# A change to a kernel

A Trainium2 kernel in raw Bass. Each change is traced through the code before it is run; then its result is given, and at the end why.

## The inputs

From the reference program:

~~~python
kernel_name = 'mk_early_fusion_d2_tok_img256_r4_02622d'
~~~

The reference program's inputs, by name, type and shape:

~~~text
x: float32 [8, 3, 64, 64]
txt: float32 [8, 77, 64]
L0_tok_ln1_g: float32 [192]
L0_tok_ln1_b: float32 [192]
L0_tok_W1: float32 [192, 64]
L0_tok_b1: float32 [64]
L0_tok_ln2_g: float32 [64]
L0_tok_ln2_b: float32 [64]
L0_tok_Wp1: float32 [64, 64]
L0_tok_bp1: float32 [64]
L0_tok_lnp_g: float32 [64]
L0_tok_lnp_b: float32 [64]
L0_tok_Wp2: float32 [64, 64]
L0_tok_bp2: float32 [64]
L0_attn_ln_g: float32 [64]
L0_attn_ln_b: float32 [64]
L0_attn_w_qkv: float32 [64, 768]
L0_attn_w_out: float32 [256, 64]
L0_attn_b_out: float32 [64]
L0_attn_res_kernel: float32 [8, 1, 33, 1]
L0_ffn_Wr: float32 [64, 8]
L0_ffn_br: float32 [8]
L0_ffn_ln_g: float32 [8, 64]
L0_ffn_ln_b: float32 [8, 64]
L0_ffn_W1: float32 [8, 64, 256]
L0_ffn_b1: float32 [8, 256]
L0_ffn_W2: float32 [8, 256, 64]
L0_ffn_b2: float32 [8, 64]
L1_attn_e: float32 [4, 512, 64]
L1_attn_p: float32 [512, 64]
L1_attn_ln_scale: float32 [64]
L1_attn_W_q: float32 [8, 64, 64]
L1_attn_W_k: float32 [8, 64, 64]
L1_attn_W_v: float32 [8, 64, 64]
L1_attn_W_o: float32 [64, 512]
L1_attn_gamma: float32 [1, 8, 1, 1]
L1_ffn_sW1: float32 [64, 64]
L1_ffn_sb1: float32 [64]
L1_ffn_sW2: float32 [64, 128]
L1_ffn_sb2: float32 [128]
L1_ffn_sW3: float32 [128, 64]
L1_ffn_sb3: float32 [64]
L1_ffn_eW1: float32 [4, 64, 128]
L1_ffn_eb1: float32 [4, 128]
L1_ffn_eW2: float32 [4, 128, 64]
L1_ffn_eb2: float32 [4, 64]
L1_ffn_eW3: float32 [4, 64, 64]
L1_ffn_eb3: float32 [4, 64]
L1_ffn_gW: float32 [64, 4]
L1_ffn_gb: float32 [4]
~~~

## The kernel

This version passes the check below. Parts that the changes do not touch are left out, as marked.

~~~python
from contextlib import ExitStack
import numpy as np
import concourse.bass as bass
from concourse import mybir
F32 = mybir.dt.float32
F32R = mybir.dt.float32r
ALU = mybir.AluOpType
ACT = mybir.ActivationFunctionType
AX = mybir.AxisListType
B = 8
D = 64
NI = 64
NX = 77
COPIES = 3
N = COPIES * NI + NX
LM = 128
PAD = -N % LM
GRP = (N + PAD) // LM
ZL = PAD // GRP
NL = LM - ZL + 1
U = NI + NX + 1
UT = U // 2
KP = 96
UL = U + KP
H = 8
DH = 32
SC = DH ** -0.5
TAPS = 33
HALO = TAPS // 2
T0W = (COPIES - 1) * NI + UT + HALO
T1C = (COPIES - 1) * NI + UT - HALO
CW = 304
NP = 270
TT = 90
NT = 3
SW = NL + DH
ITERS = 6
# ... lines 38 to 42 left out
ROOT = float(np.sqrt(ZL))
SIG = 11.0 / 16.0
N_S = -3.5 * SIG
S_D = 27.0 / 32.0
# ... lines 47 to 50 left out
def shape_constants():
    c = np.zeros((128, C_W), np.float32)
    c[:, C_ID:C_ID + 128] = np.eye(128)
    c[:D, C_CEN:C_CEN + D] = np.eye(D) - 1.0 / D
# ... lines 55 to 61 left out
    c[:, C_IOTA:C_IOTA + 8] = np.arange(8)
# ... lines 63 to 67 left out
    c[:NI, C_KW] = COPIES
    c[:D, C_II:C_II + D] = np.eye(D)
    c[D:, C_II:C_II + D] = np.eye(D)
# ... lines 71 to 89 left out
def program(nc, xpatch, txt, w1, ln1, vec, mat, wide, const, taps, out):
    with ExitStack() as ctx:
# ... lines 92 to 94 left out
        def sem(name):
            if name not in sems:
                sems[name] = nc.alloc_semaphore(name=name)
            return sems[name]
# ... lines 99 to 102 left out
        PS = ctx.enter_context(nc.psum_tensor("PS", [128, 8, 512], F32))
# ... lines 104 to 117 left out
        SEL = sb("SEL", [128, E0 // 2 * 128], F32R)
        RC = sb("RC", [NL, 1])
        RCK = sb("RCK", [NL, 1])
        HT = sb("HT", [KP, B, NP])
# ... lines 122 to 134 stand in the diff
        def at(i, n, k):
            return i * n + (k + 1)
        def started(eng, names):
            for name in names:
# ... lines 139 to 160 left out
        def ln_pe(pe, tag, src, ready, chunks, width, norms=1):
# ... lines 162 to 164 left out
            for c in range(chunks):
                o = c % 2 * D
                last = nc.tensor.matmul(PS[o:o + D, c // 2, 0:width], CO[0:KP, C_CEN:C_CEN + D], src(c),
# ... lines 168 to 189 left out
        def ln_act(act, tag, chunks, width, twice):
# ... lines 191 to 202 left out
            for n in range(len(twice)):
                for p in range(chunks // 2):
                    k = slice(2 * p * len(firsts), 2 * (p + 1) * len(firsts))
                    m = 2 * len(firsts)
                    nc.scalar.copy(LSW[0:size, n, k, :], LST[0:size, n, k].unsqueeze(2).broadcast_to([size, m, D])
                                   ).then_inc(sem(tag + "_widened"), 1)
        def ln_dve(dve, tag, chunks, width, outs):
# ... lines 210 to 217 left out
            for n, dst in enumerate(outs):
                for p in range(pairs):
# ... lines 220 to 222 left out
                    for o in range(2):
                        half = slice(o * D, (o + 1) * D)
                        nc.vector.tensor_tensor(dst(2 * p + o), LCE[half, p, 0:width], PS[half, 4 + p, 0:width],
                                                ALU.mult).then_inc(sem(tag + "_done"), 1)
        def short_ln_pe(pe, tag, src, ready, chunks, width):
            pe.wait_ge(*ready)
            for c in range(chunks):
                o = c % 2 * D
                last = nc.tensor.matmul(PS[o:o + D, c // 2, 0:width], CO[0:KP, C_CEN:C_CEN + D], src(c),
# ... lines 232 to 249 left out
        def short_ln_dve(dve, tag, chunks, width, outs):
            k = len(outs)
            for n, dst in enumerate(outs):
                for p in range(chunks // 2):
# ... lines 254 to 257 left out
                    for o in range(2):
                        half = slice(o * D, (o + 1) * D)
                        nc.vector.tensor_tensor(dst(2 * p + o), PS[half, p, 0:width], LST[half, p, n, 0:width],
                                                ALU.mult).then_inc(sem(tag + "_done"), 1)
        S = ExitStack()
        def ts(name, shape, dt=F32):
            return S.enter_context(nc.sbuf_tensor(name, shape, dt))
# ... lines 265 to 271 left out
        TK = ts("TK", [KP, 512])
# ... lines 273 to 276 left out
        LSQ = ts("LSQ", [128, 2, 2 * U])
        LST = ts("LST", [128, 2, 2, 2 * U])
        TS = B * NI
# ... lines 280 to 283 left out
        with nc.Block() as block:
            @block.sync
            def _(sp):
# ... lines 287 to 295 left out
                sp.dma_start(HU[0:D, :, NI:NI + NX], txt.rearrange("f (b n) -> f b n", b=B)).then_inc(s_load, 16)
                sp.wait_ge(sem("toeplitz"), 16)
            @block.scalar
            def _(act):
# ... lines 300 to 303 left out
                act.dma_start(TP[:, :, :], taps.rearrange("u (h n) -> u h n", h=H)).then_inc(sem("toeplitz"), 16)
# ... lines 305 to 313 left out
                short_ln_act(act, "a", 4, 2 * U, [False, True])
                act.wait_ge(sem("wvo_mm"), 1)
                nc.scalar.mul(WVO[:, :, :], PS[:, 5, :].rearrange("p (h o) -> p h o", h=H),
                              VE[:, V_LS:V_LS + 1]).then_inc(sem("wvo"), 1)
                act.wait_ge(sem("pool_raw"), 2)
                nc.scalar.mul(XAP[0:D, :, U + 1:U + NL], XAP[0:D, :, U + 1:U + NL], 1.0 / GRP).then_inc(sem("pooled"), 1)
            @block.gpsimd
# ... lines 321 to 327 stand in the diff
                pool.wait_ge(sem("more_mats"), 16)
                pool.wait_ge(s_load, 16 * 7)
                nc.gpsimd.tensor_copy(SEL[:, :], CO[:, C_SEL:C_SEL + E0 // 2 * 128])
                for o in range(0, 2 * E0, 4):
                    nc.gpsimd.tensor_tensor(MF[:, o * 128:(o + 4) * 128].rearrange("p (e n) -> p e n", e=2),
                                            MB[:, M_F1 + o * 128:M_F1 + (o + 4) * 128].rearrange("p (e n) -> p e n", e=2), VE[:, V_FG + o // 2:V_FG + o // 2 + 2].unsqueeze(2)
                                            .broadcast_to([128, 2, EH]), ALU.mult)
                nc.gpsimd.tensor_scalar(MB[:, M_Q:M_Q + 2 * H * D], MB[:, M_Q:M_Q + 2 * H * D],
                                        VE[:, V_LS:V_LS + 1], None, ALU.mult).then_inc(sem("wqk"), 1)
                for k, (y, w, n) in enumerate(((Y_S1, MA[:, W_S1:W_E1], Y_E1), (Y_E1, MB[:, 0:Y_F1 - Y_E1], Y_F1 - Y_E1),
# ... lines 338 to 341 left out
                    nc.gpsimd.tensor_tensor(WL[:, y:y + n], w, WH[:, y:y + n], ALU.subtract
# ... lines 343 to 347 left out
                nc.gpsimd.tensor_tensor(WL[:, Y_VO:Y_W], wvo, WH[:, Y_VO:Y_W], ALU.subtract).then_inc(sem("wqk"), 1)
            @block.tensor
            def _(pe):
# ... lines 351 to 369 left out
                short_ln_pe(pe, "a", lambda c: HU[:, 2 * c:2 * c + 2, :].rearrange("p b n -> p (b n)"), (sem("stream"), 1), 4, 2 * U)
# ... lines 371 to 383 left out
            def _(dve):
                v = nc.vector
                dve.wait_ge(sem("p_mean"), 1)
                v.tensor_tensor(XC0[:, :], XA0[:, :], PS[:, 0, :], ALU.subtract).then_inc(sem("p_cent"), 1)
                v.tensor_tensor(XC1[:, :], XA1[:, :], PS[0:D, 0, :], ALU.subtract).then_inc(sem("p_cent"), 1)
# ... lines 389 to 411 left out
                v.tensor_scalar(HU[0:D, :, 0:NI], PS[0:D, 4, :].rearrange("p (b n) -> p b n", b=B),
                                VE[0:D, V_BP2:V_BP2 + 1], None, ALU.add).then_inc(sem("stream"), 1)
                flat = lambda t, c: t[:, 2 * c:2 * c + 2, :].rearrange("p b n -> p (b n)")
                short_ln_dve(dve, "a", 4, 2 * U, [lambda c: flat(XL, c), lambda c: flat(HX, c)])
                dve.wait_ge(sem("a_done"), 8)
                v.tensor_scalar(XAP[0:D, :, 0:U - 1], HX[:, :, 0:U - 1], VE[0:D, V_GA:V_GA + 1], VE[0:D, V_BA:V_BA + 1],
# ... lines 418 to 420 left out
                v.tensor_copy(XC[0:D, :, HALO:HALO + COPIES * NI].rearrange("p b (r n) -> p b r n", r=COPIES),
                              XAP[0:D, :, 0:NI].unsqueeze(2).broadcast_to([D, B, COPIES, NI])).then_inc(sem("seq_built"), 1)
                v.tensor_copy(XC[0:D, :, HALO + COPIES * NI:HALO + N], XAP[0:D, :, NI:NI + NX]).then_inc(sem("seq_built"), 1)
                dve.wait_ge(sem("seq_built"), 2)
                first = GRP - PAD % GRP
                v.tensor_reduce(XAP[0:D, :, U + 1:U + 2], XC[0:D, :, HALO:HALO + first], AX.X, ALU.add
                                ).then_inc(sem("pool_raw"), 1)
                v.tensor_reduce(XAP[0:D, :, U + 2:U + NL],
                                XC[0:D, :, HALO + first:HALO + N].rearrange("p b (j t) -> p b j t", t=GRP),
# ... lines 430 to 434 left out
                v.tensor_scalar(NG[:, :], WI[:, X_GAM:X_GAM + H + 2], -1.0, None, ALU.mult)
                v.tensor_tensor(FB1[:, :], PS[:, 3, 0:2 * E0], WI[:, X_B1:X_B1 + 2 * E0], ALU.add).then_inc(sem("fb1"), 1)
        phase_over()
        S.close()
# ... lines 439 to 460 stand in the diff
        ZZ = ts("ZZ", [NL, 2, 3, H])
        ZR = ts("ZR", [NL, 2, H])
        CX = ts("CX", [DH, 3])
        CT = ts("CT", [NL, 1])
        CG = ts("CG", [DH, DH])
        ON = ts("ON", [DH, NL])
# ... lines 467 to 472 stand in the diff
        SMALL = slice(NL, SW)
        def upto(b, n, k):
            return b * n + k
        def bank(b, x):
            return x + 4 if b == 0 else x
        def quad(b, rows, width):
            return PS[0:rows, bank(b, 0):bank(b, 0) + 4, 0:width]
        with nc.Block() as block:
            @block.tensor
            def _(pe):
                def project(b):
                    if b:
                        pe.wait_ge(sem("f_pt"), upto(b - 1, 2, 2))
                    for j in range(4):
                        last = nc.tensor.matmul(PS[:, bank(b, 1 + j // 2), (j % 2) * UL:(j % 2 + 1) * UL],
                                                MA[0:KP, W_QKV + j * 128:W_QKV + (j + 1) * 128], XAP[:, b, :],
# ... lines 489 to 491 left out
                def values(b):
                    for t in range(2):
                        last = nc.tensor.matmul(PS[0:UT, bank(b, 3), t * 256:(t + 1) * 256], XAP[:, b, t * UT:(t + 1) * UT],
                                                MA[0:KP, W_QKV + 512:W_QKV + 768], start=True, stop=True)
                    last.then_inc(sem("f_v"), 1)
                def scores3(b):
# ... lines 498 to 502 left out
                    for hh in range(2):
                        for r in range(4):
                            rows = slice(32 * r, 32 * r + 32)
                            last = nc.tensor.matmul(PS[0:NL, bank(b, r), hh * U:(hh + 1) * U], QM[rows, hh, U:U + NL],
                                                    KM[rows, hh, 0:U], start=True, stop=True)
                    last.then_inc(sem("f_s3"), 1)
                def scores1(b):
                    pe.wait_ge(sem("f_e3"), upto(b, 1, 1))
                    for hh in range(2):
                        for t in range(2):
                            for r in range(4):
                                rows = slice(32 * r, 32 * r + 32)
                                c = (2 * hh + t) * NL
                                last = nc.tensor.matmul(PS[0:UT, bank(b, r), c:c + NL], QM[rows, hh, t * UT:(t + 1) * UT],
                                                        KM[rows, hh, U:U + NL], start=True, stop=True)
                    last.then_inc(sem("f_s1"), 1)
                def turn3(b):
                    pe.wait_ge(sem("f_sub1"), upto(b, 2, 2))
                    for t in range(2):
                        for h in range(H):
                            last = nc.tensor.transpose(PS[0:UT, bank(b, 2 * t + h // 4), h % 4 * NL:(h % 4 + 1) * NL],
                                                       E3[:, h, t * UT:(t + 1) * UT], ident[0:NL, 0:NL])
                        last.then_inc(sem("f_t3"), 1)
                def weigh(b):
                    pe.wait_ge(sem("f_p3"), upto(b, 2, 2))
                    for h in range(H):
                        for t in range(2):
                            last = nc.tensor.matmul(PS[0:NL, bank(b, 0), h * DH:(h + 1) * DH], P3[:, t, h, :],
                                                    VU[:, b % 3, t, h * DH:(h + 1) * DH], start=t == 0, stop=t == 1)
                    last.then_inc(sem("f_w"), 1)
                def turn1(b):
                    pe.wait_ge(sem("f_p1"), upto(b, 1, 1))
                    pe.wait_ge(sem("f_w0"), upto(b, 1, 1))
                    for h in range(H):
                        for t in range(2):
                            c = h % 2 * U + t * UT
                            last = nc.tensor.transpose(PS[0:NL, h // 2, c:c + UT], P1[:, 2 * h + t, :], ident[0:UT, 0:UT])
                        if h % 4 == 3:
                            last.then_inc(sem("f_t1"), 1)
                def start(b):
                    pe.wait_ge(sem("f_w0"), upto(b, 1, 1))
                    for q in range(2):
                        if b:
                            pe.wait_ge(sem("f_st"), upto(b - 1, STEPS, STEPS - 1 + q))
                        for h in range(4 * q, 4 * q + 4):
                            last = nc.tensor.matmul(PS[0:NL, PINV + q, h % 4 * SW:(h % 4 + 1) * SW],
                                                    AA[:, b, h, 0:NL], AA[:, b, h, :], start=True, stop=True)
                        last.then_inc(sem("f_m0"), 1)
                def step(b, it, n):
                    for q in range(2):
                        c0 = NL if n and it == ITERS - 1 else 0
# ... lines 554 to 557 left out
                        else:
                            pe.wait_ge(sem("f_y0"), upto(b, 2, q + 1))
                        x = NN if n else ST
                        for h in range(4 * q, 4 * q + 4):
                            last = nc.tensor.matmul(PS[0:NL, PINV + q, h % 4 * SW + c0:(h % 4 + 1) * SW],
                                                    x[:, h, 0:NL], x[:, h, c0:SW], start=True, stop=True)
                        last.then_inc(sem("f_m2" if n else "f_m1"), 1)
                def attend(b, hh):
                    if hh == 0:
                        pe.wait_ge(sem("f_u"), upto(b, 1, 1))
                        pe.wait_ge(sem("f_pt"), upto(b, 2, 2))
                        if b:
                            pe.wait_ge(sem("f_res"), upto(b - 1, 3, 3))
# ... lines 571 to 577 stand in the diff
                                         PT[:, b % 2, h, NI:NI + NX], start=False, stop=False, skip_group_check=True)
                    for c, h in heads:
                        nc.tensor.matmul(PS[c:c + 32, TAIL + hh, 0:T0W], VU[:, b % 3, 0, h * DH:(h + 1) * DH],
                                         TP[:, h, 0:T0W], start=False, stop=False, skip_group_check=True)
                    for c, h in heads:
                        last = nc.tensor.matmul(PS[c:c + 32, TAIL + hh, T1C:N], VU[:, b % 3, 1, h * DH:(h + 1) * DH],
                                                TP[:, h, T0W:T0W + N - T1C], start=False, stop=True, skip_group_check=True)
                    last.then_inc(sem("f_o"), 1)
                def out_proj(b):
                    pe.wait_ge(sem("f_oo"), upto(b, 1, 1))
                    for hh in range(2):
                        last = nc.tensor.matmul(PS[hh * D:(hh + 1) * D, TAIL, 0:N], WI[:, X_WO + hh * D:X_WO + (hh + 1) * D],
# ... lines 590 to 602 left out
                def proj(p, part):
                    if 2 * p + part:
                        pe.wait_ge(sem("n_qk"), 2 * p + part)
                    for j in range(2):
                        w = W_QKV + (2 * part + j) * 128
                        last = nc.tensor.matmul(PS[:, PROJ, j * 2 * KP:(j + 1) * 2 * KP].rearrange("p (b n) -> p b n", b=2),
                                                MA[0:KP, w:w + 128], XAP[:, 2 * p:2 * p + 2, U:UL], start=True, stop=True)
                    last.then_inc(sem("n_proj"), 1)
                def scores(i):
# ... lines 612 to 615 left out
                    for h in range(H):
                        r, hh = h % 4, h // 4
                        rows = slice(32 * r, 32 * r + 32)
                        last = nc.tensor.matmul(PS[0:KP, SCORES + r, hh * KP:(hh + 1) * KP], QL[rows, i // 2 % 3, hh, i % 2, :],
                                                QL[rows, i // 2 % 3, 2 + hh, i % 2, :], start=True, stop=True)
                    last.then_inc(sem("n_score"), 1)
                def sums(i):
                    pe.wait_ge(sem("n_a"), i + 1)
# ... lines 624 to 630 stand in the diff
                proj(0, 0)
                proj(0, 1)
                pe.wait_ge(sem("n_slide"), 2)
                for i in range(B):
# ... lines 635 to 650 left out
                nc.tensor.matmul(PS[0:NL, TOPS, 0:DH], ON[:, :], CG[:, :], start=True, stop=True).then_inc(sem("n_tops"), 1)
# ... lines 652 to 660 left out
            def _(act):
                def query(b):
                    act.wait_ge(sem("f_pq"), upto(b, 1, 1))
                    nc.scalar.mul(QM[:, :, :], PS[:, bank(b, 1), 0:2 * UL].rearrange("p (j n) -> p j n", j=2), SC
                                  ).then_inc(sem("f_q"), 1)
                def exps3(b):
                    act.wait_ge(sem("f_m3"), upto(b, 1, 1))
                    for h in range(H):
                        r, hh = h % 4, h // 4
                        last = nc.scalar.activation(E3[:, h, :], PS[0:NL, bank(b, r), hh * U:(hh + 1) * U], ACT.Exp,
                                                    bias=M3[:, hh, r:r + 1], accum_out=Z3[:, 1, h:h + 1])
                    last.then_inc(sem("f_e3"), 1)
                def exps1(b):
                    act.wait_ge(sem("f_sub1"), upto(b, 2, 2))
                    nc.scalar.activation(E1_[:, :, :, :], E1_[:, :, :, :], ACT.Exp).then_inc(sem("f_e1"), 1)
                def turned3(b):
# ... lines 677 to 688 stand in the diff
                    if b:
                        act.wait_ge(sem("f_out"), upto(b - 1, 1, 1))
                    nc.scalar.copy(OC[:, :, :], PS[:, TAIL:TAIL + 2, 0:N]).then_inc(sem("f_oo"), 1)
                FRONT = {0: query, 2: exps3, 6: exps1, 8: turned3, 11: turned1}
                def body(b):
                    if b:
                        act.wait_ge(sem("f_u"), upto(b - 1, 1, 1))
# ... lines 696 to 703 stand in the diff
                            if it:
# ... lines 705 to 711 stand in the diff
                                attended(b - 1)
# ... lines 713 to 719 stand in the diff
                    if p == 3:
                        act.wait_ge(sem("n_score"), 2)
                    dst = QL[:, p % 3, 2 * part:2 * part + 2, :, :]
                    if part:
                        nc.scalar.copy(dst, src).then_inc(sem("n_qk"), 1)
                    else:
                        nc.scalar.mul(dst, src, SC).then_inc(sem("n_qk"), 1)
                def halved(i):
                    act.wait_ge(sem("n_max"), i + 1)
                    if i >= 2:
                        act.wait_ge(sem("n_a"), i - 1)
                    for h in (0, 1, 4, 5):
                        r, hh = h % 4, h // 4
                        last = nc.scalar.activation(EE[:, i % 2, h, :], PS[0:NL, SCORES + r, hh * KP:hh * KP + NL], ACT.Exp,
# ... lines 734 to 736 left out
                    nc.scalar.activation(EE[:, i % 2, :, :].rearrange("p (k r) n -> p k r n", k=2)[:, :, 2:4, :],
                                         DD[:, :, :, :], ACT.Exp).then_inc(sem("n_exp"), 1)
                ALONG = {0: query, 4: exps3, 6: exps1, 7: turned3}
                warm(ACT.Exp)
                copied(0, 0)
                copied(0, 1)
                for i in range(B):
# ... lines 744 to 749 stand in the diff
                        copied(i + 1, 1)
                turned1(0)
                act.wait_ge(sem("n_rck"), 1)
                for b in range(B):
# ... lines 754 to 756 left out
            def _(pool):
                def normal1(b):
# ... lines 759 to 762 left out
                    nc.gpsimd.tensor_tensor(P1[:, :, :], E1_[:, :, :, :].rearrange("p h t n -> p (h t) n"),
                                            Z1[:, 2, :].unsqueeze(2).broadcast_to([UT, 2 * H, NL]),
                                            ALU.mult).then_inc(sem("f_p1"), 1)
                def body(b):
                    for it in range(ITERS):
                        c0 = NL if it == ITERS - 1 else 0
                        for q in range(2):
# ... lines 770 to 789 stand in the diff
                    body(b)
            @block.vector
            def _(dve):
                v = nc.vector
                def key(b):
                    dve.wait_ge(sem("f_pk"), upto(b, 1, 1))
                    v.tensor_copy(KM[:, :, :], PS[:, bank(b, 2), 0:2 * UL].rearrange("p (j n) -> p j n", j=2)
# ... lines 797 to 803 stand in the diff
                    v.tensor_reduce(M3[:, :, :].rearrange("p k r -> p r k"),
                                    quad(b, NL, 2 * U).rearrange("p r (k n) -> p r k n", k=2), AX.X, ALU.max, negate=True
                                    ).then_inc(sem("f_m3"), 1)
                def halves1(b):
                    return [quad(b, UT, 4 * NL).rearrange("p r (k t n) -> p k r t n", k=2, t=2)[:, hh, :, :, :]
# ... lines 809 to 813 left out
                def shift1(b):
                    for hh, s1 in enumerate(halves1(b)):
                        dve.wait_ge(sem("f_m1x"), upto(b, 2, hh + 1))
                        v.tensor_tensor(E1_[:, 4 * hh:4 * hh + 4, :, :], s1,
                                        M1[:, hh, :, :].unsqueeze(3).broadcast_to([UT, 4, 2, NL]),
                                        ALU.subtract).then_inc(sem("f_sub1"), 1)
                def total3(b):
                    dve.wait_ge(sem("f_e3"), upto(b, 1, 1))
                    v.tensor_reduce(Z3[:, 0, :], E3[:, :, 0:NI], AX.X, ALU.add).then_inc(sem("f_z3"), 1)
                    dve.wait_ge(sem("f_z3"), upto(b, 4, 1))
                    v.scalar_tensor_tensor(out=Z3[:, 2, :], in0=Z3[:, 0, :], scalar=float(COPIES - 1), in1=Z3[:, 1, :],
                                           op0=ALU.mult, op1=ALU.add).then_inc(sem("f_z3"), 1)
                    dve.wait_ge(sem("f_z3"), upto(b, 4, 2))
                    v.scalar_tensor_tensor(out=Z3[:, 3, :], in0=E3[:, :, U - 1], scalar=float(PAD - 1), in1=Z3[:, 2, :],
# ... lines 828 to 842 left out
                    e1 = E1_[:, :, :, :].rearrange("p h t n -> p (h t) n")
                    dve.wait_ge(sem("f_z1"), upto(b, 3, 2))
                    v.reciprocal(Z1[:, 2, :], Z1[:, 1, :]).then_inc(sem("f_z1"), 1)
                    v.tensor_scalar(e1[:, :, 0], e1[:, :, 0], ROOT, None, ALU.mult).then_inc(sem("f_e10"), 1)
# ... lines 847 to 853 stand in the diff
                    own = slice(b, b + 1)
                    dve.wait_ge(sem("f_out"), upto(b, 1, 1))
                    v.tensor_tensor(flat(HT[0:D, own, 0:COPIES * NI]).rearrange("p (r n) -> p r n", r=COPIES),
                                    PS[0:D, TAIL, 0:COPIES * NI].rearrange("p (r n) -> p r n", r=COPIES),
                                    flat(HX[:, own, 0:NI]).unsqueeze(1).broadcast_to([D, COPIES, NI]), ALU.add
                                    ).then_inc(sem("f_res"), 1)
                    v.tensor_tensor(flat(HT[0:D, own, COPIES * NI:N]), PS[0:D, TAIL, COPIES * NI:N], flat(HX[:, own, NI:NI + NX]),
                                    ALU.add).then_inc(sem("f_res"), 1)
                    dve.wait_ge(sem("f_res"), upto(b, 3, 2))
                    v.tensor_tensor(flat(HT[0:D, own, 0:N]), PS[D:128, TAIL, 0:N], flat(HT[0:D, own, 0:N]), ALU.add
# ... lines 864 to 866 left out
                def body(b):
                    for it in range(ITERS):
                        c0 = NL if it == ITERS - 1 else 0
                        for n in range(2):
                            for q in range(2):
# ... lines 872 to 884 stand in the diff
                            k = 2 * it + n
                            if b and k == 9:
                                residual(b - 1)
                            if b + 1 < B:
                                for work in FRONT.get(k, ()):
                                    work(b + 1)
                score = PS[0:NL, SCORES:SCORES + 4, 0:2 * KP].rearrange("p r (k n) -> p r k n", k=2)[:, :, :, 0:NL]
                def shifted(i):
# ... lines 893 to 898 left out
                    v.tensor_tensor(DD[:, :, :, :].rearrange("p k r n -> p r k n"), score[:, 2:4, :, :],
                                    MX[:, :, 2:4].rearrange("p k r -> p r k").unsqueeze(3).broadcast_to([NL, 2, 2, NL]),
                                    ALU.add).then_inc(sem("n_sub"), 1)
                def summed(i):
                    e = EE[:, i % 2, :, :]
# ... lines 904 to 915 left out
                    if i >= 2:
                        dve.wait_ge(sem("n_a"), i - 1)
# ... lines 918 to 930 left out
                sums = PS[KP:128, SUMS, 0:B * H // DH * NL].rearrange("p (g n) -> p g n", n=NL)
# ... lines 932 to 938 left out
                v.tensor_scalar(CG[:, :], ident[0:DH, 0:DH], CX[:, 2:3], None, ALU.mult).then_inc(sem("n_diag"), 1)
                small(0)
                dve.wait_ge(sem("n_tops"), 1)
                v.tensor_reduce(CT[:, :], PS[0:NL, TOPS, 0:DH], AX.X, ALU.max).then_inc(sem("n_top"), 1)
                dve.wait_ge(sem("n_top"), 4)
                v.reciprocal(RC[:, :], CT[:, :]).then_inc(sem("n_rc"), 1)
                dve.wait_ge(sem("n_rc"), 1)
                v.tensor_scalar(RCK[:, :], RC[:, :], SIG, None, ALU.mult).then_inc(sem("n_rck"), 1)
# ... lines 947 to 974 left out
        def router_act(act, tag, n, gates):
# ... lines 976 to 981 left out
            for q in range(5):
                w = min(5, B * NT - 5 * q) * TT
                nc.scalar.copy(WT[0:n, :, :].rearrange("p b n -> p (b n)")[:, 5 * TT * q:5 * TT * q + w],
                               PS[0:n, 1 + q, 0:w]).then_inc(sem(tag + "_wt"), 1)
        def router_dve(dve, tag, bias, n, gates):
# ... lines 987 to 993 left out
            wide = lambda x: x.unsqueeze(2).broadcast_to([TT, K, n])
            iota = CO[0:TT, C_IOTA:C_IOTA + n].unsqueeze(1).broadcast_to([TT, K, n])
            L, D_, T, O1, O2 = (x[:, :, 0:n] for x in (RL, RD, RT, R1, R2))
            dve.wait_ge(sem(tag + "_logit"), 1)
            step(v.tensor_tensor(L, PS[0:TT, 7, 0:K * n].rearrange("p (k n) -> p k n", n=n),
                                 bias.unsqueeze(1).broadcast_to([TT, K, n]), ALU.add))
            step(v.tensor_reduce(RM[:, 0, :], L, AX.X, ALU.max))
            v.tensor_tensor(D_, L, wide(RM[:, 0, :]), ALU.subtract).then_inc(sem(tag + "_sub"), 1)
# ... lines 1002 to 1013 left out
            if gates:
# ... lines 1015 to 1017 left out
                v.tensor_tensor(D_, T, wide(RM[:, 2, :]), ALU.subtract).then_inc(sem(tag + "_gsub"), 1)
# ... lines 1019 to 1023 left out
            for q in range(5):
# ... lines 1025 to 1027 left out
                v.tensor_tensor(part[32:32 + n, :], PS[0:n, 1 + q, 0:w], part[0:n, :], ALU.subtract)
        def split_pool(pool, tag, src, done):
            for c in range(NCH):
# ... lines 1031 to 1033 left out
                nc.gpsimd.tensor_tensor(XM[D:128, :, :].rearrange("p b n -> p (b n)")[:, CH * c:CH * (c + 1)],
                                        chunk(src, c), chunk(XM, c), ALU.subtract).then_inc(sem(tag + "_low"), 1)
# ... lines 1036 to 1069 left out
        S = ExitStack()
# ... lines 1071 to 1141 left out
        S = ExitStack()
# ... lines 1143 to 1152 left out
        with nc.Block() as block:
            @block.tensor
            def _(pe):
# ... lines 1156 to 1160 left out
                ln_pe(pe, "c", lambda c: chunk(HT, c, KP), (sem("halves_in"), NCH), NCH, CH)
# ... lines 1162 to 1167 left out
            def _(act):
                ln_act(act, "c", NCH, CH, [True])
                for c in range(NCH):
                    act.wait_ge(sem("c_done"), c + 1)
                    nc.scalar.copy(chunk(XM, c), chunk(XN, c)).then_inc(sem("c_high"), 1)
# ... lines 1173 to 1184 left out
        UN = H + 1
        PAIRS = H // 2
        VT0, VT1, VLAST = PAIRS, PAIRS + 1, PAIRS + 2
        with nc.Block() as block:
# ... lines 1189 to 1210 left out
            def _(pe):
# ... lines 1212 to 1216 left out
                def norms(i, o, p):
                    bank = 7 * (o % 2)
# ... lines 1219 to 1252 left out
                def scores(i, o, u):
# ... lines 1254 to 1256 left out
                    for t in range(2):
                        bank = 1 + (2 * UN * a + 2 * u + t) % 4
# ... lines 1259 to 1327 left out
            def _(dve):
# ... lines 1329 to 1347 left out
                def clamp(i, o, u):
# ... lines 1349 to 1351 left out
                    for t in range(2):
                        bank = 1 + (2 * UN * a + 2 * u + t) % 4
# ... lines 1354 to 1358 left out
                def body(i, o, ahead):
# ... lines 1360 to 1368 left out
                    v.tensor_tensor(mine, PS[0:D, 7 * o, 0:N], mine, ALU.add).then_inc(sem("d_half"), 1)
                    need(dve, ("d_half", atb("d_half", i, o, 1, 1)))
                    v.tensor_tensor(mine, PS[D:128, 7 * o, 0:N], mine, ALU.add).then_inc(sem("d_res"), 1)
# ... lines 1372 to 1398 left out
        S = ExitStack()
# ... lines 1400 to 1408 left out
        with nc.Block() as block:
# ... lines 1410 to 1432 left out
            def _(pe):
                def first_layer(i, o):
                    x = XM[:, bass.ds(i + o, 1), :].rearrange("p a n -> p (a n)")
                    need(pe, ("g_h1", nxt(i, o, 4, 0)))
                    for bank, y, m in ((0, Y_E1, 128), (1, Y_E1 + 128, 128), (2, Y_E1 + 256, 128),
                                       (3, Y_E1 + 384, 128), (4, Y_S1, D)):
                        if bank == 3:
                            need(pe, ("g_s2", nxt(i, o, 1, 0)), ("g_os", at(i, 1, 0)))
                        for k, w in enumerate((WH, WL)):
                            last = nc.tensor.matmul(PS[0:m, bank, 0:NP], w[:, y:y + m], x, start=k == 0, stop=k == 1)
                        last.then_inc(sem("g_l1"), 1)
                def second_layer(i, o):
                    need(pe, ("g_s1", nxt(i, o, 1, 1)))
                    nc.tensor.matmul(PS[:, 4, 0:NP], MA[0:KP, W_S2:W_S2 + 128], S1[:, :], start=True, stop=True
# ... lines 1447 to 1464 left out
                def output(i, ahead):
# ... lines 1466 to 1468 left out
                    for t in range(NT):
# ... lines 1470 to 1473 left out
                        last = nc.tensor.matmul(fin, HF[:, tok], ident[0:KP, 0:D], start=False, stop=True)
# ... lines 1475 to 1487 left out
            def _(act):
# ... lines 1489 to 1505 left out
                def gates(i):
                    for q in range(2):
                        need(act, ("g_gate", at(i, 2, q + 1)), ("g_yg", at(i, 2, 0)))
                        nc.scalar.copy(GB[:, q, :], PS[:, 7, 0:NP]).then_inc(sem("g_gb"), 1)
# ... lines 1510 to 1549 left out
_OUT = (B, N, D)
def kernel(**inputs):
    import concourse.bacc as bacc
    from concourse.bass_utils import run_bass_kernel_spmd as run
    a = {k: np.asarray(v) for k, v in inputs.items()}
    t = lambda m: np.ascontiguousarray(m)
    x = a["x"].reshape(B, 3, 8, 8, 8, 8).transpose(3, 5, 1, 0, 2, 4).reshape(PF, B * NI)
    txt = a["txt"].transpose(2, 0, 1).reshape(D, B * NX)
    ln1 = np.stack([a["L0_tok_ln1_g"], a["L0_tok_ln1_b"]], 1)
    names = ["L0_tok_b1", "L0_tok_ln2_g", "L0_tok_ln2_b", "L0_tok_bp1", "L0_tok_lnp_g", "L0_tok_lnp_b", "L0_tok_bp2",
             "L0_attn_ln_g", "L0_attn_ln_b", "L0_attn_b_out", "L1_attn_ln_scale", "L1_ffn_sb1"]
    vec = np.concatenate([np.stack([a[n] for n in names], 1), a["L0_ffn_ln_g"].T, a["L0_ffn_ln_b"].T], 1)
    side = lambda w: w.transpose(1, 0, 2).reshape(w.shape[1], -1)
    w_qkv = a["L0_attn_w_qkv"]
    mat = np.concatenate([
# ... lines 1565 to 1567 left out
        a["L1_attn_W_o"].reshape(D, H, D).transpose(2, 1, 0).reshape(D, H * D),
        side(a["L0_ffn_W1"])], 1)
    rows = lambda r: np.broadcast_to(r[None, :], (128, r.shape[0]))
    halves = lambda w: w.reshape(2, 128, -1).transpose(1, 0, 2)
    kernel_taps = a["L0_attn_res_kernel"].reshape(H, TAPS)
    band = np.zeros((2 * UT, H, N), np.float32)
    for m in range(N):
# ... lines 1575 to 1581 stand in the diff
    e3 = e3.reshape(128, 2 * 128)
    wide = np.concatenate([
        a["L0_ffn_b1"].reshape(E0 * 2, 128).T, a["L1_ffn_sb2"][:, None], a["L1_ffn_eb1"].T,
        a["L1_ffn_eb2"].reshape(2, 128).T, rows(a["L1_attn_gamma"].reshape(H)),
        np.repeat(a["L1_attn_gamma"].reshape(2, 4), 32, 1).T, rows(a["L0_ffn_br"]),
        rows(a["L1_ffn_gb"]), a["L1_ffn_sW3"], side(a["L1_ffn_eW2"]), e3,
        halves(a["L0_attn_w_out"]).reshape(128, -1),
        a["L0_ffn_W2"].reshape(E0 * 2, 128, D).transpose(1, 0, 2).reshape(128, -1),
        a["L0_ffn_b2"].reshape(4, 128).T, np.concatenate([a["L1_ffn_sb3"]] * 2)[:, None],
        a["L1_ffn_eb3"].reshape(2, 128).T], 1)
    arrays = {"xpatch": x, "txt": txt, "w1": a["L0_tok_W1"], "ln1": ln1, "vec": np.concatenate([vec, vec], 0), "mat": np.concatenate([mat, mat], 0), "wide": wide,
              "const": shape_constants(), "taps": taps}
# ... lines 1594 to 1599 left out
~~~

## The check

Each version is built for the chip and then run in the instruction-level simulator with its race detector on. The run must end, and the outputs must be finite and agree with the reference within bounds. A version can fail by a data race, a semaphore race, a deadlock, NaN or inf, wrong values, a read of memory that it has not written, or a refusal by the build. The simulator fills memory that was never written with NaN and refuses most reads of bytes that still belong to an earlier tile.

## Change 1, to the kernel above

~~~diff
--- before.py
+++ after.py
@@ -122,13 +122,13 @@
         first = ExitStack()
         def fs(name, shape, dt=F32):
             return first.enter_context(nc.sbuf_tensor(name, shape, dt))
-        TP = fs("TP", [UT, H, T0W + N - T1C])
+        TP = fs("TP", [128, H, T0W + N - T1C])
         HU = fs("HU", [KP, B, U])
         XL = fs("XL", [D, B, U])
         HX = fs("HX", [D, B, U])
         XAP = fs("XAP", [KP, B, UL])
         XC = fs("XC", [D, B, CW])
-        AA = fs("AA", [NL, B, H, SW])
+        AA = fs("AA", [128, B, H, SW])
         s_load = sem("loaded")
         def col(t, c, p=128, n=1):
             return t[0:p, c:c + n]
@@ -321,7 +321,7 @@
             def _(pool):
                 for k, pad in enumerate((TK[D:KP, :], HU[D:KP, :, :], HU[0:D, :, U - 1:U], XC[:, :, :],
                                          XAP[D:KP, :, :], XAP[0:D, :, U - 1:U + 1], XAP[0:D, :, U + NL:UL],
-                                         HT[0:D, :, N:NP], HT[D:KP, :, :])):
+                                         HT[0:D, :, N:NP], HT[D:KP, :, :], AA[D:128, :, :, :])):
                     nc.gpsimd.memset(pad, 0.0).then_inc(sem("zeroed"), 1)
                     pool.wait_ge(sem("zeroed"), k + 1)
                 pool.wait_ge(sem("mats"), 16)
@@ -439,22 +439,23 @@
         S = ExitStack()
         QM = ts("QM", [128, 2, UL])
         KM = ts("KM", [128, 2, UL])
-        VU = ts("VU", [UT, 3, 2, H * DH])
+        VU = ts("VU", [128, 3, 2, H * DH])
         M3 = ts("M3", [NL, 2, 4])
         E3 = ts("E3", [NL, H, U])
         Z3 = ts("Z3", [NL, 4, H])
-        P3 = ts("P3", [UT, 2, H, NL])
+        P3 = ts("P3", [128, 2, H, NL])
         M1 = ts("M1", [UT, 2, 4, 2])
         E1_ = ts("E1_", [UT, H, 2, NL])
         P1 = ts("P1", [UT, 2 * H, NL])
         Z1 = ts("Z1", [UT, 3, 2 * H])
-        PT = ts("PT", [NL, 2, H, U])
-        ST = ts("ST", [NL, H, SW])
-        SNT = ts("SNT", [128, 3, H, SW])
-        SA, NN, TD = (SNT[0:NL, k, :, :] for k in range(3))
-        UU = ts("UU", [NL, 2, H, DH])
+        PT = ts("PT", [128, 2, H, U])
+        ST = ts("ST", [128, H, SW])
+        NN = ts("NN", [128, H, SW])
+        STD = ts("STD", [128, 3 * 8 * KP])
+        SA, TD = (STD[0:NL, k * H * SW:(k + 1) * H * SW].rearrange("p (h n) -> p h n", h=H) for k in range(2))
+        UU = ts("UU", [128, 2, H, DH])
         OC = ts("OC", [128, 2, N])
-        QL = SNT[:, :, :, :].rearrange("p k h n -> p (k h n)")[:, 0:3 * 8 * KP].rearrange("p (s j b n) -> p s j b n", s=3, j=4, b=2)
+        QL = STD[:, :].rearrange("p (s j b n) -> p s j b n", s=3, j=4, b=2)
         DD = ts("DD", [NL, 2, 2, NL])
         EE = ts("EE", [NL, 2, H, NL])
         MX = ts("MX", [NL, 2, 4])
@@ -467,6 +468,7 @@
         SL = ts("SL", [NL, 2 * DH - 1])
         SCORES, PROJ, PINV, TAIL = 0, 4, 4, 6
         SUMS, TOPS = 3, 1
+        PADS = 6
         STEPS = 2 * ITERS
         heads4 = lambda x: x.rearrange("p (g n) -> p g n", g=4)
         by_row = lambda x: x.rearrange("p (k r) n -> p r k n", k=2)
@@ -571,7 +573,7 @@
                     heads = [(32 * r, 4 * hh + r) for r in range(4)]
                     for c, h in heads:
                         nc.tensor.matmul(PS[c:c + 32, TAIL + hh, 0:COPIES * NI], UU[:, b % 2, h, :],
-                                         PT[:, b % 2, h, 0:NI].unsqueeze(1).broadcast_to([NL, COPIES, NI]),
+                                         PT[:, b % 2, h, 0:NI].unsqueeze(1).broadcast_to([128, COPIES, NI]),
                                          start=True, stop=False, skip_group_check=True)
                     for c, h in heads:
                         nc.tensor.matmul(PS[c:c + 32, TAIL + hh, COPIES * NI:N], UU[:, b % 2, h, :],
@@ -624,7 +626,7 @@
                     for h in range(H):
                         c = i * H + h
                         last = nc.tensor.matmul(PS[KP:128, SUMS, c // DH * NL:(c // DH + 1) * NL],
-                                                SL[:, DH - 1 - c % DH:2 * DH - 1 - c % DH], AA[:, i, h, 0:NL],
+                                                SL[:, DH - 1 - c % DH:2 * DH - 1 - c % DH], AA[0:NL, i, h, 0:NL],
                                                 start=c == 0, stop=c == B * H - 1, skip_group_check=True)
                     last.then_inc(sem("n_sums"), 1)
                 ALONG = {0: project, 1: values, 3: scores3, 5: scores1, 7: turn3}
@@ -677,12 +679,12 @@
                     for t in range(2):
                         act.wait_ge(sem("f_t3"), upto(b, 2, t + 1))
                         src = PS[0:UT, bank(b, 2 * t):bank(b, 2 * t) + 2, 0:4 * NL]
-                        dst = P3[:, t, :, :].rearrange("p (k g) n -> p k (g n)", k=2)
+                        dst = P3[0:UT, t, :, :].rearrange("p (k g) n -> p k (g n)", k=2)
                         nc.scalar.mul(dst, src, CO[0:UT, C_KW + t:C_KW + t + 1]).then_inc(sem("f_p3"), 1)
                 def turned1(b):
                     for s in range(2):
                         act.wait_ge(sem("f_t1"), upto(b, 2, s + 1))
-                        nc.scalar.copy(PT[:, b % 2, 4 * s:4 * s + 4, :].rearrange("p (k g) n -> p k (g n)", k=2),
+                        nc.scalar.copy(PT[0:NL, b % 2, 4 * s:4 * s + 4, :].rearrange("p (k g) n -> p k (g n)", k=2),
                                        PS[0:NL, 2 * s:2 * s + 2, 0:2 * U]).then_inc(sem("f_pt"), 1)
                 def attended(b):
                     act.wait_ge(sem("f_o"), upto(b, 2, 2))
@@ -696,8 +698,8 @@
                     for q in range(2):
                         act.wait_ge(sem("f_m0"), upto(b, 2, q + 1))
                         both = heads4(PS[0:NL, PINV + q, 0:4 * SW])
-                        nc.scalar.mul(ST[:, 4 * q:4 * q + 4, 0:NL], both[:, :, 0:NL], RCK[:, 0:1])
-                        nc.scalar.copy(ST[:, 4 * q:4 * q + 4, SMALL], both[:, :, SMALL]).then_inc(sem("f_y0"), 1)
+                        nc.scalar.mul(ST[0:NL, 4 * q:4 * q + 4, 0:NL], both[:, :, 0:NL], RCK[:, 0:1])
+                        nc.scalar.copy(ST[0:NL, 4 * q:4 * q + 4, SMALL], both[:, :, SMALL]).then_inc(sem("f_y0"), 1)
                     for it in range(ITERS):
                         c0 = NL if it == ITERS - 1 else 0
                         for q in range(2):
@@ -705,7 +707,7 @@
                                 act.wait_ge(sem("f_st"), upto(b, STEPS, 2 * it - 1 + q))
                             else:
                                 act.wait_ge(sem("f_y0"), upto(b, 2, q + 1))
-                            nc.scalar.mul(SA[:, 4 * q:4 * q + 4, c0:SW], ST[:, 4 * q:4 * q + 4, c0:SW], S_D
+                            nc.scalar.mul(SA[:, 4 * q:4 * q + 4, c0:SW], ST[0:NL, 4 * q:4 * q + 4, c0:SW], S_D
                                           ).then_inc(sem("f_sa"), 1)
                         for k in (2 * it, 2 * it + 1):
                             if b and k == 6:
@@ -713,7 +715,7 @@
                             if b + 1 < B and k in FRONT:
                                 FRONT[k](b + 1)
                     act.wait_ge(sem("f_st"), upto(b, STEPS, STEPS))
-                    nc.scalar.mul(UU[:, b % 2, :, :], ST[:, :, SMALL], RC[:, 0:1]).then_inc(sem("f_u"), 1)
+                    nc.scalar.mul(UU[0:NL, b % 2, :, :], ST[0:NL, :, SMALL], RC[:, 0:1]).then_inc(sem("f_u"), 1)
                 def copied(p, part):
                     act.wait_ge(sem("n_proj"), 2 * p + part + 1)
                     src = PS[:, PROJ, 0:4 * KP].rearrange("p (j b n) -> p j b n", j=2, b=2)
@@ -744,6 +746,8 @@
                     if i + 1 < B // 2:
                         copied(i + 1, 0)
                     halved(i)
+                    if i == 7:
+                        act.wait_ge(sem("n_pad"), PADS)
                     if i in ALONG:
                         ALONG[i](0)
                     if i + 1 < B // 2:
@@ -770,20 +774,30 @@
                             pool.wait_ge(sem("f_sa"), upto(b, STEPS, 2 * it + q + 1))
                             pool.wait_ge(sem("f_n"), upto(b, STEPS, 2 * it + q + 1))
                             nc.gpsimd.tensor_tensor(TD[:, 4 * q:4 * q + 4, c0:SW], SA[:, 4 * q:4 * q + 4, c0:SW],
-                                                    NN[:, 4 * q:4 * q + 4, c0:SW], ALU.subtract).then_inc(sem("f_td"), 1)
+                                                    NN[0:NL, 4 * q:4 * q + 4, c0:SW], ALU.subtract).then_inc(sem("f_td"), 1)
                         if b + 1 < B and it == 4:
                             normal1(b + 1)
                 def normalised(i):
                     pool.wait_ge(sem("n_zr"), i + 1)
                     pool.wait_ge(sem("n_e0"), i + 1)
-                    nc.gpsimd.tensor_tensor(AA[:, i, :, 0:NL], EE[:, i % 2, :, :],
+                    nc.gpsimd.tensor_tensor(AA[0:NL, i, :, 0:NL], EE[:, i % 2, :, :],
                                             ZR[:, i % 2, :].unsqueeze(2).broadcast_to([NL, H, NL]),
                                             ALU.mult).then_inc(sem("n_a"), 1)
+                nc.gpsimd.memset(VU[D:128, :, :, :], 0.0).then_inc(sem("n_pad"), 1)
+                pool.wait_ge(sem("n_pad"), 1)
                 nc.gpsimd.memset(SL[:, :], 0.0).then_inc(sem("n_slide"), 1)
                 pool.wait_ge(sem("n_slide"), 1)
                 nc.gpsimd.tensor_copy(SL[:, DH - 1:DH], CO[0:NL, C_DV:C_DV + 1]).then_inc(sem("n_slide"), 1)
                 nc.gpsimd.memset(ON[:, :], 1.0).then_inc(sem("n_ones"), 1)
+                pads = [P3[D:128, :, :, :], ST[D:128, :, :], NN[D:128, :, :], PT[D:128, :, :, :], UU[D:128, :, :, :]]
                 for i in range(B):
+                    if i < PADS - 1:
+                        if i:
+                            pool.wait_ge(sem("n_a"), i)
+                        else:
+                            pool.wait_ge(sem("n_slide"), 2)
+                        nc.gpsimd.memset(pads[i], 0.0).then_inc(sem("n_pad"), 1)
+                        pool.wait_ge(sem("n_pad"), i + 2)
                     normalised(i)
                 normal1(0)
                 for b in range(B):
@@ -797,7 +811,9 @@
                                   ).then_inc(sem("f_k"), 1)
                 def value(b):
                     dve.wait_ge(sem("f_v"), upto(b, 1, 1))
-                    v.tensor_copy(VU[:, b % 3, :, :], PS[0:UT, bank(b, 3), :].rearrange("p (t n) -> p t n", t=2)
+                    if b == 0:
+                        dve.wait_ge(sem("n_pad"), 1)
+                    v.tensor_copy(VU[0:UT, b % 3, :, :], PS[0:UT, bank(b, 3), :].rearrange("p (t n) -> p t n", t=2)
                                   ).then_inc(sem("f_vu"), 1)
                 def top3(b):
                     dve.wait_ge(sem("f_s3"), upto(b, 1, 1))
@@ -847,7 +863,7 @@
                 def small(b):
                     dve.wait_ge(sem("f_w"), upto(b, 1, 1))
                     dve.wait_ge(sem("f_r3"), upto(b, 1, 1))
-                    v.tensor_tensor(AA[:, b, :, SMALL], PS[0:NL, bank(b, 0), 0:H * DH].rearrange("p (g n) -> p g n", g=H),
+                    v.tensor_tensor(AA[0:NL, b, :, SMALL], PS[0:NL, bank(b, 0), 0:H * DH].rearrange("p (g n) -> p g n", g=H),
                                     Z3[:, 2, :].unsqueeze(2).broadcast_to([NL, H, DH]), ALU.mult).then_inc(sem("f_w0"), 1)
                 def residual(b):
                     flat = lambda x: x.rearrange("p a n -> p (a n)")
@@ -872,13 +888,13 @@
                                 own = slice(4 * q, 4 * q + 4)
                                 if n == 0:
                                     dve.wait_ge(sem("f_m1"), upto(b, STEPS, 2 * it + q + 1))
-                                    v.scalar_tensor_tensor(out=NN[:, own, :], in0=ST[:, own, :], scalar=N_S,
+                                    v.scalar_tensor_tensor(out=NN[0:NL, own, :], in0=ST[0:NL, own, :], scalar=N_S,
                                                            in1=heads4(PS[0:NL, PINV + q, 0:4 * SW]),
                                                            op0=ALU.mult, op1=ALU.add).then_inc(sem("f_n"), 1)
                                 else:
                                     dve.wait_ge(sem("f_m2"), upto(b, STEPS, 2 * it + q + 1))
                                     dve.wait_ge(sem("f_td"), upto(b, STEPS, 2 * it + q + 1))
-                                    v.scalar_tensor_tensor(out=ST[:, own, c0:SW],
+                                    v.scalar_tensor_tensor(out=ST[0:NL, own, c0:SW],
                                                            in0=heads4(PS[0:NL, PINV + q, 0:4 * SW])[:, :, c0:SW],
                                                            scalar=S_M, in1=TD[:, own, c0:SW],
                                                            op0=ALU.mult, op1=ALU.add).then_inc(sem("f_st"), 1)
@@ -1575,7 +1591,9 @@
         u = m % NI if m < COPIES * NI else m - (COPIES - 1) * NI
         for n in range(max(0, m - HALO), min(N, m + HALO + 1)):
             band[u, :, n] = kernel_taps[:, m - n + HALO]
-    taps = np.concatenate([band[:UT, :, :T0W], band[UT:, :, T1C:]], 2).reshape(UT, -1)
+    taps = np.zeros((128, H, T0W + N - T1C), np.float32)
+    taps[:UT] = np.concatenate([band[:UT, :, :T0W], band[UT:, :, T1C:]], 2)
+    taps = taps.reshape(128, -1)
     e3 = np.zeros((2, D, 2, 2, D), np.float32)
     for o in range(2):
         e3[o, :, :, o, :] = a["L1_ffn_eW3"][o::2].transpose(1, 0, 2)
~~~

### Trace

1. Hunks in order.
   - TP and AA grow from UT/NL rows to 128.
   - The first pool block zeroes AA[64:128] as a tenth pad on `zeroed`.
   - VU, P3, PT, ST and UU become 128 rows. SNT is split into NN (own, 128 rows) and STD (SA, TD and QL views).
   - `PADS = 6` is added.
   - `attend` broadcasts to 128 rows, and `sums` takes AA[0:NL].
   - turned3, turned1, the ST/SA/UU writers, TD and the DVE writers are cut to 0:UT or 0:NL.
   - ACT waits on `n_pad` at i == 7. The pool gains VU and five more memsets on `n_pad`. `value(0)` waits for `n_pad` 1.
   - The host pads `taps` to 128 rows.

2. Numbers. N = 269, PAD = 115, GRP = 3, ZL = 38, NL = 91, U = 142, UT = 71, UL = 238, SW = 123, T0W = 215, T1C = 183. TP's last dimension is 215 + 86 = 301.

3. TP. Is the DMA shape equal on both sides? The host array is (128, 8, 301). `taps[:UT]` receives a concat of (71, 8, 215) and (71, 8, 86), which is (71, 8, 301). After reshape(128, -1), the load `TP[:, :, :], taps.rearrange("u (h n) -> u h n", h=H)` gives [128, 8, 301] twice. Rows 71..127 arrive as zeros. The DRAM declaration is in left-out lines.

4. AA. The memset covers partitions 64..127, starting at a quadrant boundary, on all columns including SMALL. Rows 64..90 are overwritten later by `AA[0:NL, i, :, 0:NL]` (pool) and `AA[0:NL, b, :, SMALL]` (DVE). Both are in the next block, behind `phase_over()`, and the pool's own `pool.wait_ge(sem("zeroed"), k + 1)` reaches 10 first. Other engines' waits on `zeroed` are not printed, but a tenth increment comes after the nine old ones, so a wait at 9 or less keeps its meaning. `start` reads all 128 rows: 0..90 data, 91..127 zero. `sums` pairs SL's 91 rows with AA[0:NL], so contraction sizes agree.

5. STD. 3*8*96 = 2304 floats. SA is 0:984 and TD is 984:1968, so both fit, and each rearranges to [91, 8, 123]. QL covers 3*4*2*96 = 2304, which matches. Can TD or SA overwrite QL while PE still reads it? SA's first write follows ACT's wait on `f_y0`, which follows `f_m0` from `start(0)`. That needs `f_w0`, hence `f_w`, which PE issues after its `scores`; the Trainium skill's TensorE page says matmuls complete in program order. TD waits on `f_sa` and `f_n`, and `f_n` needs `f_m1`. Both are ordered. NN no longer overlaps QL, so a pad memset of NN during the Nystrom scores does not damage QL.

6. Pool count on `n_pad`. The VU memset gives 1, then the pool waits for 1. SL and ON follow. At i = 0 it waits for `n_slide` 2, memsets P3 and waits for n_pad 2. At i = 1 it waits for n_a 1, memsets ST and waits for 3. At i = 2 NN gives 4, at i = 3 PT gives 5, at i = 4 UU gives 6. From i = 5 to 7, `i < PADS - 1` is false. The total of 6 equals PADS. Each increment is observed before the next one is issued, so no threshold can be met by a different increment.

7. Is the VU write ordered? `value(0)` writes rows 0:71 while the memset covers 64..127, an overlap at 64..70. `dve.wait_ge(sem("n_pad"), 1)` precedes the copy. The memset covers all three slots, so b = 1 and b = 2 find zeros in rows 71..127. Later b writes are behind the same DVE wait.

8. P3, ST, PT and UU overlap at 64..70 or 64..90 with ACT writes. ACT's table is `{0: query, 4: exps3, 6: exps1, 7: turned3}`. The first P3 write is turned3 at i = 7, and the wait on n_pad 6 stands before `if i in ALONG`. turned1(0), body(0) and UU come afterwards on ACT. ST is also written by DVE, but only after `f_m2`, which depends on the ACT writes.

9. NN is written by DVE, with no direct pad wait. Could `NN[0:NL, own, :]` meet the memset of rows 64..127? DVE waits for `f_m1`; PE's first step follows `f_y0`, which ACT increments after n_pad 6. The chain is pool, n_pad, ACT, f_y0, PE, f_m1, DVE, so the write is ordered.

10. Are the PE reads of the pads ordered and written?
    - weigh(0) uses P3[:, t, h, :] and VU[:, 0, t, ...] after `f_p3`, whose source ACT saw n_pad 6. That covers P3 and VU pad rows, both zero. The VU data's `f_vu` wait is in left-out lines and unchanged.
    - start(0) is behind `f_w0`.
    - step reads ST after `f_y0` or `f_st` and NN after a wait in left-out lines. NN's pad is covered by program order, since PE had already taken `f_y0`.
    - attend(0) waits for `f_u` and `f_pt`. UU and PT memsets cover both b%2 slots, and VU with TP is 128 against 128.
    - Step widths with c0 = 91 stay inside 123.

    No pad row is left unwritten, and every pair is zero times zero, so no NaN enters a sum.

11. Deadlock. ACT at i = 7 needs the memset at i = 4, which needs n_a 4, so normalised(3), fed by DVE summed(3) and ACT halved(3). All of those are earlier in each stream. The pool's wait n_a >= i at trip i needs only its own normalised(i-1). DVE's new wait needs only the pool's first instruction. No cycle is formed.

12. Operand shapes. turned3: dst P3[0:71] to [71, 2, 364] against PS[0:71, 2 banks, 364]. turned1: PT[0:91, b%2, 4 heads] to [91, 2, 284] against the same. UU[0:91, b%2] is [91, 8, 32] against ST[0:91, :, SMALL]. The attend rhs is [128, 3, 64] into 192 columns. The NN and ST halves are [91, 4, 123], [91, 4, 91] or [91, 4, 32]. The pool touches SBUF only. Memset starts are all at 64 with 64 rows, the same form as the earlier HU and HT pads.

13. PSUM. Output regions are untouched, and contraction of 91 or 71 rows becomes 128 from row 0. Start and stop flags are unchanged, and M and output quadrants are the same.

14. Space. SNT was 2952 floats; NN + STD is 984 + 2304 = 3288, so growth is 1344 bytes per partition. Widening rows costs nothing, because fewer rows already reserve the bytes on all partitions. The total depends on left-out allocations and cannot be formed. One semaphore name is added.

15. Values. Added rows contribute exact zeros, so results stay unchanged up to summation order. Old names: no printed line still uses SNT, and the left-out lines cannot be checked.

16. Weighing. No fault is found. The riskiest new access is the pool memset of P3/ST/PT/UU[64:128] beside ACT's writes to rows 64..90, closed by `act.wait_ge(sem("n_pad"), PADS)` before turned3. NN is closed through the f_y0 and f_m1 chain. Residual risk lies in the unseen space total and left-out lines. The forecast is a pass.

Verdict before the run: it passes the check (chance of passing: 90 in 100).

### Result

The version passed the check. It also gave the right result on a Trainium2 chip.

## Why change 1 passed

A near version failed with a data race:

~~~text
RaceCondition: Serialization hazard (Pool instruction with Q7 core 4 writing SBUF partitions 64-79 then Pool instruction with Q7 core 0 writing SBUF partitions 64-79): the earlier instruction is Pool instruction #32 and engine Pool is only synchronized with Pool instructions through #31 when the current instruction issues; two Q7 cores both reading, or both writing, the same 16 SBUF partitions at the same time can corrupt data and hang the Pool engine (seen on trn2 hardware). Make the Pool engine wait for the earlier instruction's completion before it issues the current one.
Earlier instruction:
[cut]
~~~

From that version to this one:

~~~diff
--- before.py
+++ after.py
@@ -793,4 +793,8 @@
                 for i in range(B):
                     if i < PADS - 1:
+                        if i:
+                            pool.wait_ge(sem("n_a"), i)
+                        else:
+                            pool.wait_ge(sem("n_slide"), 2)
                         nc.gpsimd.memset(pads[i], 0.0).then_inc(sem("n_pad"), 1)
                         pool.wait_ge(sem("n_pad"), i + 2)
~~~

The risky place is the Pool queue, where the new pad memsets start at partition 64 and the tensor operations around them start at 0. By the message's account, core 0 of a memset on `pads[i]` writes partitions 64-79. Core 4 of an operation over `NL` = 91 rows from partition 0 writes the same ones. The deciding rule comes from the message: two Q7 cores writing the same 16 partitions need a completion wait between their instructions. The Trainium skill's GPSIMD page adds that consecutive Pool instructions are no barrier between cores.

Before the memset on `pads[0]` the earlier writer is the `SL` tensor_copy, closed by `pool.wait_ge(sem("n_slide"), 2)`. For i = 1 to 4 it is `normalised(i-1)`, closed by `pool.wait_ge(sem("n_a"), i)`. The near version lacks exactly these lines. Its pair is likely the `SL` copy and the `P3` memset. The copy is the first unwaited writer of 64-79 in this block, and `pool.wait_ge(sem("n_slide"), 1)` syncs Pool through the instruction before it.

The opposite order, memset then `normalised(i)`, is closed by `pool.wait_ge(sem("n_pad"), i + 2)`. The `VU` memset before the `SL` memset is closed by `pool.wait_ge(sem("n_pad"), 1)`. The buffers differ, so address overlap plays no part.

The trace in hindsight. The forecast was right, but the decisive risk was never named. Step 6 wrote down the waits on `n_slide` 2 and `n_a`, yet used them only for semaphore counts and the deadlock check; no step asked which Q7 core writes partitions 64-79. Steps 7 to 10 soundly close the data order and the written rows. Step 12 is false in "all at 64 with 64 rows, the same form as the earlier HU and HT pads": `HU[D:KP, :, :]` and `HT[D:KP, :, :]` cover 64 to 95, which is 32 rows. The result settles the doubts on space and on the left-out lines in steps 3, 4, 14 and 15. Steps 5 and 10 also rested partly on left-out lines.

To carry over. When Pool instructions starting at partition 64 are put among Pool instructions starting at partition 0, check for a completion wait in both directions wherever different Q7 cores reach the same 16 partitions, even if the tiles differ.
